# A change to a kernel

A Trainium2 kernel in raw Bass. Each change is traced through the code before it is run; then its result is given, and at the end why.

## The inputs

From the reference program:

~~~python
kernel_name = 'mk_seq_preln_d2_jaxref_r4_a6b921'
~~~

The reference program's inputs, by name, type and shape:

~~~text
L0_attn_X: float32 [2, 2048, 256]
L0_attn_Wq: float32 [256, 256]
L0_attn_Wv: float32 [256, 256]
L0_attn_q_norm_w: float32 [16, 16]
L0_attn_v_norm_w: float32 [16, 16]
L0_ffn_Wg: float32 [16, 256]
L0_ffn_bg: float32 [16]
L0_ffn_Wgu: float32 [16, 256, 512]
L0_ffn_bgu: float32 [16, 512]
L0_ffn_Wd: float32 [16, 256, 256]
L0_ffn_bd: float32 [16, 256]
L1_attn_w_down_q: float32 [128, 256]
L1_attn_w_down_kv: float32 [128, 256]
L1_attn_w_up_q: float32 [1024, 128]
L1_attn_w_up_k: float32 [1024, 128]
L1_attn_w_up_v: float32 [1024, 128]
L1_attn_w_out: float32 [256, 1024]
L1_attn_ln_scale: float32 [256]
L1_attn_ln_bias: float32 [256]
L1_ffn_gate_w: float32 [64, 256]
L1_ffn_w_gate: float32 [64, 192, 256]
L1_ffn_w_up: float32 [64, 192, 256]
L1_ffn_w_down: float32 [64, 256, 192]
~~~

## The kernel

This version passes the check below. Parts that the changes do not touch are left out, as marked.

~~~python
import numpy as np
import concourse.bass as bass
from concourse import mybir
from contextlib import ExitStack
F32 = mybir.dt.float32
F32R = mybir.dt.float32r
BF16 = mybir.dt.bfloat16
U32 = mybir.dt.uint32
ACT = mybir.ActivationFunctionType
ALU = mybir.AluOpType
X = mybir.AxisListType.X
B, L, D = 2, 2048, 256
T = B * L
P = 128
NT = T // P
# ... lines 16 to 20 left out
QB = 512
# ... lines 22 to 24 left out
E1, K1_, F1 = 64, 8, 192
CAP = 64
# ... lines 27 to 41 left out
def shape_constants():
    c = np.zeros((P, sum(w for _, w in CONST)), np.float32)
    r = np.arange(P)
    def put(name, value):
# ... lines 46 to 91 left out
class Kernel:
    def __init__(self, nc, ins, out):
        self.nc, self.ins, self.out = nc, ins, out
        self.held = []
    def build(self):
# ... lines 97 to 103 stand in the diff
        self.qT = nc.dram_tensor("qT", (PAIRS, 2, DH, L), F32)
        self.kT = nc.dram_tensor("kT", (PAIRS, 2, DH, L), F32)
        self.vT = nc.dram_tensor("vT", (PAIRS, P, KC, P), F32)
        self.o_dram = nc.dram_tensor("o_dram", (PAIRS, P, L), F32)
        self.den = nc.dram_tensor("den", (PAIRS, 2, L), F32)
        self.rden = nc.dram_tensor("rden", (2, PAIRS * 2, L), F32)
        self.xn1 = nc.dram_tensor("xn1", (T, D + E1), F32)
        with ExitStack() as keep:
            self.C = keep.enter_context(nc.sbuf_tensor("C", [P, sum(w for _, w in CONST)], F32))
            self.tri = keep.enter_context(nc.sbuf_tensor("tri", [P, P], BF16))
            self.ones_bf = keep.enter_context(nc.sbuf_tensor("ones_bf", [P, P], BF16))
            self.eps = keep.enter_context(nc.sbuf_tensor("eps", [P, 2], F32))
            with ExitStack() as xs:
                self.x = xs.enter_context(nc.sbuf_tensor("x_sb", [P, NT, D], F32))
                self.bgu0 = self.x[:].rearrange("p (e r) d -> p e (r d)", e=E0)
                self.tile_expert = xs.enter_context(nc.sbuf_tensor("tile_expert", [1, 2, ST0 + 1], U32))
                self.wgu0 = xs.enter_context(nc.sbuf_tensor("wgu0", [P, E0, DC, 2 * F0], F32))
                self.wd0 = xs.enter_context(nc.sbuf_tensor("wd0", [P, E0, DC, D], F32))
# ... lines 122 to 124 left out
            self.release()
            self.softmax_attention()
# ... lines 127 to 133 stand in the diff
                self.expert_pairs()
            self.add_odd()
# ... lines 136 to 139 left out
    def scope(self, stage):
        ctx, nc = ExitStack(), self.nc
        sb = lambda name, shape, dt=F32: ctx.enter_context(nc.sbuf_tensor(f"{stage}_{name}", shape, dt))
        ps = lambda name, shape, dt=F32: ctx.enter_context(nc.psum_tensor(f"{stage}_{name}", shape, dt))
# ... lines 144 to 151 left out
    def linear_attention(self):
        nc, ins, x = self.nc, self.ins, self.x
        ctx, sb, ps, sem = self.scope("la")
        E, K, Q = E0, K0, NT // 4
# ... lines 156 to 158 left out
        with ctx:
# ... lines 160 to 164 left out
            mv1, mv2 = sb("mv1", [P, NT, 2]), sb("mv2", [P, NT, 2])
            std1, std2 = sb("std1", [P, NT]), sb("std2", [P, NT])
            rstd1, rstd2 = sb("rstd1", [P, NT]), sb("rstd2", [P, NT])
            nb1, nb2 = sb("nb1", [P, NT]), sb("nb2", [P, NT])
# ... lines 169 to 183 left out
            xr = sb("xr", [P, 8, D])
# ... lines 185 to 199 left out
            slot = sb("slot", [P, 2, 4, K], U32)
            entry = sb("entry", [P, 2, 4, K, 2])
            cnt, ntl, endt, off, onesf = (sb(n, [P, E]) for n in ("cnt", "ntl", "endt", "off", "onesf"))
            cnti = sb("cnti", [P, E], U32)
# ... lines 204 to 208 left out
            names = ["consts", "const_ready", "weights", "norms", "router", "biases", "fill_ready", "zero_ready", "zeroed", "filled",
                     "padded", "pq_ready", "fixed", "stat_ready", "mv1_ready", "std1_ready", "rstd1_ready", "nb1_ready",
                     "xn_ready", "tq_ready", "xnT_ready", "qv_ready", "sq_ready", "qc_ready", "ss_ready", "rt_ready",
# ... lines 212 to 218 stand in the diff
            ident, causal, iota = self.const("ident"), self.const("causal"), self.const("iota")[:, 0:E]
            blocks, parity = self.const("blocks"), self.const("parity")
            block = ctx.enter_context(nc.Block())
# ... lines 222 to 229 left out
            FIRST, END = -12, NT + 10
            ps_l, ps_p = ps_o[:, D:D + 4 * E], ps_o[:, D + 4 * E:D + 8 * E]
            def tile(t):
                return 0 <= t < NT
            def kvs(t):
                return t - t // TB
            def sums(t):
# ... lines 237 to 241 left out
            def _(sp):
# ... lines 243 to 252 left out
                for q in range(1, Q):
                    load_x(q)
                sp.dma_start(wg[:], ins["router0"].rearrange("(c p) n -> p c n", p=P)).then_inc(s["router"], 16)
                sp.dma_start(bg[:], ins["bg"].partition_broadcast(P)).then_inc(s["router"], 16)
# ... lines 257 to 265 stand in the diff
                    sp.dma_start(flat[:, n:n + FILL], fill[:]).then_inc(s["filled"], 16)
                for e in range(E):
                    sp.dma_start(self.wgu0[:, e], ins["Wgu"][e].rearrange("(c p) n -> p c n", p=P))\
                        .then_inc(s["experts_in"], 16)
                    sp.dma_start(self.wd0[:, e], ins["Wd"][e].rearrange("(c p) n -> p c n", p=P))\
                        .then_inc(s["experts_in"], 16)
# ... lines 272 to 291 stand in the diff
                pool.memset(self.eps[:, 0:1], LN_EPS).then_inc(s["const_ready"], 1)
                pool.memset(self.eps[:, 1:2], RMS_EPS).then_inc(s["const_ready"], 1)
                pool.memset(self.ones_bf[:], 1.0).then_inc(s["const_ready"], 1)
                pool.memset(vn[:], 0.0).then_inc(s["padded"], 1)
                pool.memset(xr[:], 0.0).then_inc(s["zero_ready"], 1)
                pool.memset(fill[:].bitcast(U32)[:, :, 0], DROP).then_inc(s["fill_ready"], 1)
                pool.memset(fill[:, :, 1], 0.0).then_inc(s["fill_ready"], 1)
                pool.wait_ge(s["padded"], 1)
                def normed(t):
# ... lines 301 to 305 left out
                    pool.tensor_tensor(qn[:, t % 3].rearrange("p (h d) -> p h d", d=D0),
                                       qc[:, t % 2, 0:D].rearrange("p (h d) -> p h d", d=D0),
                                       factor[:, 0:H0].broadcast_to([P, H0, D0]), ALU.mult).then_inc(s["qn_ready"], 1)
# ... lines 309 to 312 left out
                    pool.tensor_tensor(vn[:, t % RV, :, 0::2, :],
                                       qc[:, t % 2, D:].rearrange("p (g r d) -> p g r d", r=2, d=D0),
                                       factor.broadcast_to([P, H0 // 2, 2, D0]), ALU.mult).then_inc(s["vn_ready"], 1)
                def add_state(t):
# ... lines 317 to 319 left out
                    if t % TB > 1:
                        pool.wait_ge(s["state_ready"], sums(t))
                    pool.tensor_tensor(state[:, (t + 1) % 2], state[:, t % 2], kvm[:, t % 2], ALU.add)\
                        .then_inc(s["state_ready"], 1)
                def scatter(t):
# ... lines 325 to 327 left out
                    pool.wait_ge(s["staged"], q + 1)
                    for k in range(K):
                        pool.indirect_dma_start(self.table0[:],
                                                bass.IndirectOffsetOnAxis(ap=slot[:, q % 2, t % 4, k:k + 1], axis=0),
                                                entry[:, q % 2, t % 4, k, :], None, bounds_check=BLOCKS0 * P - 1,
                                                oob_is_err=False).then_inc(s[f"scat{q % 2}"], 16)
# ... lines 334 to 340 left out
                for r in range(2):
                    pool.wait_ge(s[f"scat{r}"], 16 * K * NT // 2)
            @block.vector
            def _(dve):
                link = Chain(dve, s["own"])
                dve.memset(seen[:], 0.0).then_inc(s["seen_ready"], 1)
                dve.memset(onesf[:], 1.0).then_inc(s["fixed"], 1)
                dve.wait_ge(s["consts"], 16)
                dve.tensor_copy(self.tri[:], self.const("before")).then_inc(s["fixed"], 1)
# ... lines 350 to 356 left out
                def factors(q, mv, std, rstd, nb, name):
                    at4 = slice(4 * q, 4 * q + 4)
                    dve.wait_ge(s[f"std{name}_ready"], q + 1)
                    dve.reciprocal(rstd[:, at4], std[:, at4]).then_inc(s[f"rstd{name}_ready"], 1)
                    dve.wait_ge(s[f"rstd{name}_ready"], q + 1)
                    dve.scalar_tensor_tensor(nb[:, at4], mv[:, at4, 0], -1.0, rstd[:, at4], ALU.mult, ALU.mult)\
                        .then_inc(s[f"nb{name}_ready"], 1)
# ... lines 364 to 381 left out
                def update(t):
                    if t % TB != LAST:
                        dve.wait_ge(s["kv_ready"], kvs(t + 1))
                        if t > 1:
                            dve.wait_ge(s["state_ready"], sums(t - 1))
# ... lines 387 to 390 left out
                    dve.tensor_tensor(x[:, t], ps_o[:, 0:D], x[:, t], ALU.add).then_inc(s["xa_ready"], 1)
                def logits(q):
# ... lines 393 to 395 left out
                    dve.tensor_tensor(lg[:], ps_l.rearrange("p (t e) -> p t e", t=4),
                                      bg[:].unsqueeze(1).broadcast_to([P, 4, E]), ALU.add).then_inc(s["lg_ready"], 1)
                def choose(q):
# ... lines 399 to 402 left out
                    if q > 1:
                        dve.wait_ge(s[f"scat{q % 2}"], 16 * 4 * K * (q // 2))
# ... lines 405 to 412 left out
                    with nc.allow_low_precision(reason="sums of one-hot rows: 0 or 1"):
                        dve.tensor_tensor(mask[:, q % 2], hot[:, :, 0], hot[:, :, 1], ALU.add).then_inc(s["mask_ready"], 1)
                def counted(q):
                    dve.wait_ge(s["pos_ready"], q + 1)
                    dve.tensor_tensor(hotp[:], hot[:], ps_p.rearrange("p (t e) -> p t e", t=4).unsqueeze(2)
                                      .broadcast_to([P, 4, K, E]), ALU.mult).then_inc(s["pos_read"], 1)
                def place(q):
                    with nc.allow_low_precision(reason="counts up to 32"):
                        link(dve.tensor_reduce(msum[:], mask[:, q % 2].rearrange("p t e -> p e t"), X, ALU.add))
                        dve.tensor_tensor(seen[:], seen[:], msum[:], ALU.add).then_inc(s["seen_ready"], 1)
                    dve.wait_ge(s["pos_read"], q + 1)
                    link(dve.tensor_reduce(pos[:], hotp[:], X, ALU.add))
                    link(dve.scalar_tensor_tensor(slotf[:], idx[:], float(T), pos[:], ALU.mult, ALU.add))
                    dve.tensor_copy(slot[:, q % 2], slotf[:])
                    dve.tensor_copy(entry[:, q % 2].bitcast(U32)[:, :, :, 0],
                                    self.const("token")[:, 4 * q:4 * q + 4].unsqueeze(2).broadcast_to([P, 4, K]))\
                        .then_inc(s["staged"], 1)
                def split_biases():
                    dve.wait_ge(s["biases"], 16)
                    part = Chain(dve, s["bias_split"])
                    part(dve.tensor_copy(bpart[:, 0], bsrc))
                    part(dve.tensor_tensor(brest, bsrc, bpart[:, 0], ALU.subtract))
                    part(dve.tensor_copy(bpart[:, 1], brest))
                    part(dve.tensor_tensor(bsrc, brest, bpart[:, 1], ALU.subtract))
# ... lines 437 to 442 stand in the diff
                        factors(0, mv1, std1, rstd1, nb1, "1")
                        dve.wait_ge(s["norms"], 16)
                        dve.tensor_tensor(pq[:], parity.unsqueeze(1).broadcast_to([P, DC, 2]),
                                          normw[:, :, 0:1].broadcast_to([P, DC, 2]), ALU.mult).then_inc(s["pq_ready"], 1)
                        link(dve.tensor_tensor(blocksw[:], blocks.unsqueeze(1).broadcast_to([P, DC, P]),
                                               normw[:, :, 0:1].broadcast_to([P, DC, P]), ALU.mult))
# ... lines 449 to 466 left out
                    if tile(i):
                        measure(i, (s["xa_ready"], i + 1), mv2, s["mv2_ready"])
                    t = i + 10
# ... lines 470 to 476 stand in the diff
                    if tile(j - 1) and (j - 1) % 4 == 3:
                        place((j - 1) // 4)
                dve.wait_ge(s["fixed"], 2)
                dve.wait_ge(s["cnt_ready"], 1)
                link(dve.tensor_scalar(cnt[:], ps_p[:, 0:E], float(P - 1), None, ALU.add))
# ... lines 482 to 484 left out
                link(dve.tensor_tensor_scan(endt[:], onesf[:], ntl[:], 0.0, ALU.mult, ALU.add))
# ... lines 486 to 490 left out
                link(dve.tensor_reduce(texp, below, X, ALU.add))
                link(dve.tensor_scalar(self.tile_expert[:, 0], texp, float(E - 1), None, ALU.min))
# ... lines 493 to 503 left out
            def _(act):
# ... lines 505 to 556 left out
                        .then_inc(s["rt_ready"], 1)
                def routed(t):
# ... lines 559 to 565 stand in the diff
                    act.activation(xr[:, t % 8], x[:, t], ACT.Identity, bias=nb2[:, t:t + 1], scale=rstd2[:, t:t + 1])\
                        .then_inc(s["xr_ready"], 1)
# ... lines 568 to 596 left out
            def _(pe):
# ... lines 598 to 606 left out
                def positions(q):
# ... lines 608 to 611 left out
                    pe.wait_ge(s["seen_ready"], q + 1)
# ... lines 613 to 618 left out
                    pe.matmul(ps_p.rearrange("p (t e) -> p t e", e=E), self.ones_bf[:],
                              seen[:].unsqueeze(1).broadcast_to([P, 4, E]), start=False, stop=True, skip_group_check=True)\
                        .then_inc(s["pos_ready"], 1)
# ... lines 622 to 640 left out
                def outputs_T(t):
                    pe.wait_ge(s["kvm_ready"], kvs(t))
                    if t % TB > 1:
                        pe.wait_ge(s["state_ready"], sums(t))
# ... lines 645 to 686 left out
                for i in range(FIRST, END):
# ... lines 688 to 704 left out
                    if tile(j):
                        if i > 0:
                            pe.wait_ge(s["xa_ready"], min(i, NT))
                        if j >= 4 and j % 4 == 0:
                            pe.wait_ge(s["lg_ready"], j // 4)
                        if j >= 5 and j % 4 == 1:
                            pe.wait_ge(s["pos_read"], j // 4)
                        logits(j)
                    if tile(j - 1) and (j - 1) % 4 == 3:
                        pe.wait_ge(s["xa_ready"], min(i, NT))
# ... lines 715 to 718 left out
                    if tile(i - 7):
# ... lines 720 to 727 left out
                        if i - 7 == NT - 3:
                            pe.wait_ge(s["qc_ready"], NT)
                        routed(i - 7)
                    if tile(i):
# ... lines 732 to 735 left out
                        if tile(j - 1) and (j - 1) % 4 == 3:
                            pe.wait_ge(s["pos_read"], (j - 1) // 4 + 1)
                        outputs(i)
                        update(i)
                pe.wait_ge(s["seen_ready"], Q + 1)
                pe.wait_ge(s["pos_read"], Q)
                pe.matmul(ps_p[:, 0:E], self.ones_bf[:], seen[:], start=True, stop=True, skip_group_check=True)\
                    .then_inc(s["cnt_ready"], 1)
    def experts(self):
        nc = self.nc
        F, N = F0, ST0 + 1
        M = F // P
        RE, RX, RY = 12, 8, 4
        AHEAD = 6
        targets = (self.x_acc[:], self.x_odd[:])
        ctx, sb, ps, sem = self.scope("ex")
        with ctx:
# ... lines 753 to 778 left out
            def _(sp):
                sp.dma_start(bias[:], self.bias_dram[:]).then_inc(s["bias_in"], 16)
                blocks = self.table0[:].rearrange("(n p) w -> p n w", p=P)
                for i in range(N):
# ... lines 783 to 785 left out
                    sp.dma_start(ent[:, i % RE], blocks[:, bass.ds(b, 1)].squeeze(1)).then_inc(s[f"e{i % RE}"], 16)
            @block.gpsimd
            def _(pool):
# ... lines 789 to 792 left out
                def gather(i):
# ... lines 794 to 796 left out
                    pool.indirect_dma_start(xg[:, i % RX], None, self.xn_dram[:], rows(i),
                                            bounds_check=T - 1, oob_is_err=False).then_inc(s[f"g{i % RX}"], 16)
                for i in range(AHEAD):
                    gather(i)
                for i in range(N):
# ... lines 802 to 804 left out
                    pool.indirect_dma_start(targets[i % 2], rows(i), y[:, i % RY], None, bounds_check=T - 1,
                                            oob_is_err=False, compute_op=ALU.add).then_inc(s[f"scat{i % 2}"], 16)
# ... lines 807 to 811 left out
            def _(pe):
# ... lines 813 to 829 left out
                def hidden(i):
                    pe.wait_ge(s["hid_ready"], i + 1)
                    if i > 1:
                        pe.wait_ge(s["hT_ready"], i - 1)
# ... lines 834 to 836 left out
                def down(i, e):
# ... lines 838 to 842 left out
                    pe.wait_ge(s["hT_ready"], i + 1)
# ... lines 844 to 846 left out
                    m.then_inc(s["y_ready"], 1)
# ... lines 848 to 863 left out
            def _(act):
# ... lines 865 to 875 left out
                def hidden(i):
                    act.wait_ge(s["h_ready"], i + 1)
                    if i > 1:
                        act.wait_ge(s["y_ready"], i - 1)
                    act.activation(hidT[:, i % 2], ps_h[:, i % 2, 0:M * P].rearrange("p (c r) -> p c r", c=M), ACT.Copy)\
                        .then_inc(s["hT_ready"], 1)
# ... lines 882 to 884 left out
                def scaled(i):
                    act.wait_ge(s["wt_ready"], i + 1)
                    act.wait_ge(s["y_ready"], i + 1)
# ... lines 888 to 905 left out
            def _(dve):
# ... lines 907 to 922 left out
                for i in range(N):
# ... lines 924 to 926 left out
                    dve.tensor_tensor(glu[:, i % 2], gate[:, i % 2], sig[:, i % 2], ALU.mult).then_inc(s["glu_ready"], 1)
# ... lines 928 to 935 left out
    def project(self):
# ... lines 937 to 939 left out
        CH = 512
        NC = T // CH
        TC = CH // P
        QT = NT // 4
        G = W // (2 * P)
        with ctx:
# ... lines 946 to 980 left out
            acc = self.x_acc[:].rearrange("(n p) d -> p n d", p=P)
            odd = self.x_odd[:].rearrange("(n p) d -> p n d", p=P)
# ... lines 983 to 985 left out
            def _(sp):
                def load(q):
                    part = slice(q * QT, (q + 1) * QT)
                    sp.dma_start(x[:, part], acc[:, part]).then_inc(s[f"x{q}"], 16)
                    sp.dma_start(xo[:, q % 2], odd[:, part]).then_inc(s[f"x{q}"], 16)
# ... lines 991 to 998 left out
                for c in range(NC):
# ... lines 1000 to 1003 left out
                    for i in range(2 * G):
# ... lines 1005 to 1007 left out
                        sp.dma_start(dst[:, :, at], rot[:, n % 2]).then_inc(s[f"r{n % 2}_out"], 16)
                        if i % 2 == 1:
# ... lines 1010 to 1012 left out
                            sp.dma_start(dst, vo[:, t % 2].rearrange("p (g c) -> p g c", c=P))\
                                .then_inc(s[f"v{t % 2}_out"], 16)
                    sp.wait_ge(s["x_sum"], (c + 1) * TC)
                    sp.dma_start(acc[:, c * TC:(c + 1) * TC], x[:, c * TC:(c + 1) * TC]).then_inc(s["x_out"], 16)
                sp.wait_ge(s["x_out"], 16 * NC)
                for r in range(2):
                    sp.wait_ge(s[f"r{r}_out"], 16 * NC * G)
                    sp.wait_ge(s[f"v{r}_out"], 16 * NT // 2)
            @block.vector
            def _(dve):
                link = Chain(dve, s["own"])
                def statistics(q):
                    part, p = slice(q * QT, (q + 1) * QT), q % 2
# ... lines 1026 to 1034 left out
                def first_factors(q):
# ... lines 1036 to 1039 left out
                    dve.tensor_tensor(var2[:, p], var2[:, p], r1[:, p], ALU.mult).then_inc(s["var_ready"], 1)
# ... lines 1041 to 1202 left out
    def softmax_attention(self):
        nc = self.nc
        SLOTS = NQB * KC // 2
# ... lines 1206 to 1212 left out
        with ctx:
# ... lines 1214 to 1237 left out
            ps_v = ps("ps_v", [P, 2, QB])
# ... lines 1239 to 1245 left out
            def _(sp):
                def load_raw(pr, hh):
                    sp.dma_start(raw[hh][0:DH].bitcast(F32), self.qT[bass.ds(pr, 1), hh].squeeze(0)).then_inc(s[f"raw{hh}"], 16)
                    sp.dma_start(raw[hh][DH:P].bitcast(F32), self.kT[bass.ds(pr, 1), hh].squeeze(0)).then_inc(s[f"raw{hh}"], 16)
# ... lines 1250 to 1269 left out
                def store_o(pr, hh, qb):
                    sp.wait_ge(s["o_ready"], pr * (2 * NQB) + (hh * NQB + qb + 3))
                    stand_alone(sp, s["turns"])
                    sp.dma_start(self.o_dram[bass.ds(pr, 1), hh * DH:(hh + 1) * DH, qb * QB:(qb + 1) * QB].squeeze(0),
                                 o_st[0:DH, qb % 2]).then_inc(s[f"o{qb % 2}_out"], 16)
                    sp.dma_start(self.den[bass.ds(pr, 1), hh, qb * QB:(qb + 1) * QB],
                                 o_st[DH:DH + 1, qb % 2]).then_inc(s[f"o{qb % 2}_out"], 16)
# ... lines 1277 to 1313 left out
                for pr in range(1, PAIRS - 1):
                    for hh in range(2):
                        head(pr, hh, False, False)
                        ahead(pr, hh)
                        if pr * 2 + hh == H:
                            for ob in range(2):
                                sp.wait_ge(s[f"o{ob}_out"], 32 + 64 * H)
                            sp.dma_start(dn[:], self.heads_flat(self.den, 0)).then_inc(s["den"], 16)
                        if pr * 2 + hh == H + 2:
                            sp.wait_ge(s["recip"], 3)
                            for part, src in ((0, rh), (1, rl)):
                                sp.dma_start(self.heads_flat(self.rden[part], 0), src[:].bitcast(F32)).then_inc(s["rden"], 16)
# ... lines 1326 to 1328 left out
                for ob in range(2):
                    sp.wait_ge(s[f"o{ob}_out"], 32 + 32 * HEADS * NQB // 2)
                sp.wait_ge(s["rden"], 32)
            @block.gpsimd
            def _(pool):
# ... lines 1334 to 1339 left out
                def split_values(g, hh, half, i):
                    if i == 0:
                        pool.wait_ge(s[f"v{hh}"], half * 16 + 16)
# ... lines 1343 to 1381 left out
            def _(dve):
                def cut_low(base, hh, half, i):
                    if i == 0:
                        dve.wait_ge(s[f"raw{hh}"], half * 32 + 32)
# ... lines 1386 to 1397 left out
                def stabilisers(base, hh, j):
# ... lines 1399 to 1405 left out
                    dve.tensor_scalar(nmh[:, qb], mg[:], -1.0, None, ALU.mult).then_inc(s["own"], 1)
# ... lines 1407 to 1463 left out
            def _(act):
# ... lines 1465 to 1469 left out
                def output(g, qb):
                    act.wait_ge(s["pv_done"], g * SLOTS + ((qb + 1) * PER + NP))
                    act.wait_ge(s[f"o{qb % 2}_out"], g * 64 + (32 * (qb // 2) + 32))
                    act.activation(o_st[:, qb % 2], ps_v[0:DH + 1, qb % 2], ACT.Copy).then_inc(s["o_ready"], 1)
                def gather_queries(g, hh, half, qb):
                    if qb == 0:
                        act.wait_ge(s[f"kq{hh}"], half * 64 + 64)
# ... lines 1477 to 1502 left out
            def _(pe):
                pe.wait_ge(s["fixed"], 4)
                def products(base, hh, half, j):
                    qb, i = j // PER, j % PER
                    if j == 0:
                        pe.wait_ge(s[f"kq{hh}"], half * 64 + 64)
# ... lines 1509 to 1520 left out
                def scores(g, hh, half, n, j):
                    if n >= SLOTS:
                        g, half, hh, n = g + 1, half + hh, 1 - hh, n - SLOTS
# ... lines 1524 to 1575 left out
    def output_projection(self):
# ... lines 1577 to 1579 left out
        CH = 512
        NC = T // CH
        TC = CH // P
# ... lines 1583 to 1585 left out
        K = K1_
        ROUNDS = CAP // 8
        with ctx:
# ... lines 1589 to 1598 left out
            xs = sb("xs", [P, 2, TC, D])
# ... lines 1600 to 1622 left out
            ps_v = ps("ps_v", [P, CH])
# ... lines 1624 to 1631 left out
            def _(sp):
                def load(c):
# ... lines 1634 to 1636 left out
                    for part in range(2):
                        sp.dma_start(rows[part * 2 * G:(part + 1) * 2 * G, c % OB].bitcast(F32),
                                     self.rden[part, b * 2 * G:(b + 1) * 2 * G, at]).then_inc(s[f"r{c % OB}"], 16)
# ... lines 1640 to 1645 left out
                def store_rows(c):
                    sp.wait_ge(s["xn_ready"], (c + 1) * TC)
                    sp.wait_ge(s["w_ready"], c + 1)
                    sp.dma_start(self.xn1[c * CH:(c + 1) * CH].rearrange("(n p) d -> p n d", p=P), xn[:, c % 2])\
                        .then_inc(s[f"xn{c % 2}_out"], 16)
                def bring_candidates(p):
                    sp.wait_ge(s["cand_ready"], p + 1)
                    for h in range(2):
                        sp.dma_start(every[:, h, p], cand[h * E1:(h + 1) * E1, p]).then_inc(s["cand_in"], 16)
# ... lines 1655 to 1664 left out
                for part, src in ((0, rh), (1, rl)):
                    sp.dma_start(self.heads_flat(self.rden[part], B - 1), src[:].bitcast(F32)).then_inc(s["rden"], 16)
                FETCH = -(-self.WR // NC)
                for c in range(NC):
# ... lines 1669 to 1675 stand in the diff
                        sp.wait_ge(s["r_ready"], (c + 1) * G)
                        if c + OB == NC // B:
# ... lines 1678 to 1681 left out
                    if c + 2 < NC:
                        sp.wait_ge(s["xn_ready"], (c + 1) * TC)
                        sp.wait_ge(s[f"x{c % 2}_out"], 16 * (c // 2 + 1))
# ... lines 1685 to 1689 left out
                for r in range(2):
                    sp.wait_ge(s[f"x{r}_out"], 16 * NC // 2)
                    sp.wait_ge(s[f"xn{r}_out"], 16 * NC // 2)
                sp.wait_ge(s["fetched"], 32 * self.WR)
            @block.vector
            def _(dve):
                link = Chain(dve, s["own"])
                def norm(c, g):
# ... lines 1698 to 1701 left out
                    dve.tensor_tensor(oT[:, c % OB, g], oT[:, c % OB, g], ps_r[:, g % 2], ALU.mult).then_inc(s["norm_ready"], 1)
                def add(c, t):
                    dve.wait_ge(s[f"x{c % 2}"], 16 * (c // 2 + 1))
                    dve.wait_ge(s["out_ready"], c * TC + t + 1)
                    dve.tensor_tensor(xs[:, c % 2, t], ps_o[:, t % 2, 0:D], xs[:, c % 2, t], ALU.add).then_inc(s["added"], 1)
                    dve.wait_ge(s["added"], c * TC + t + 1)
                    dve.bn_stats(stats[:, t], xs[:, c % 2, t]).then_inc(s["stat"], 1)
# ... lines 1709 to 1712 left out
                def factors(c):
                    dve.wait_ge(s["std_ready"], c + 1)
                    if c > 1:
                        dve.wait_ge(s["xn_ready"], (c - 1) * TC)
                    link(dve.reciprocal(rs[:, c % 2], std[:, c % 2]))
                    dve.scalar_tensor_tensor(nb[:, c % 2], mv[:, c % 2, :, 0], -1.0, rs[:, c % 2], ALU.mult, ALU.mult)\
                        .then_inc(s["ln_ready"], 1)
                def largest(c):
                    dve.wait_ge(s["l_ready"], c + 1)
                    for t in range(TC):
                        dve.max(top[:, t], ps_l[:, t, 0:E1]).then_inc(s["top_ready"], 1)
                def chosen(c):
                    dve.wait_ge(s["top_ready"], (c + 1) * TC)
                    for t in range(TC):
                        dve.match_replace(rep[:, t], top[:, t], ps_l[:, t, 0:E1], NEG).then_inc(s["rep_ready"], 1)
# ... lines 1728 to 1731 left out
                def weigh(c):
# ... lines 1733 to 1735 left out
                    dve.scalar_tensor_tensor(val[:, :, c % 2], rep[:], NEG,
                                             self.const("left")[:, c * TC:(c + 1) * TC].unsqueeze(2).broadcast_to([P, TC, E1]),
                                             ALU.is_equal, ALU.mult).then_inc(s["val_ready"], 1)
# ... lines 1739 to 1742 left out
                    if c > 1:
                        dve.wait_ge(s[f"xn{c % 2}_out"], 16 * (c // 2))
# ... lines 1745 to 1764 left out
                for c in range(NC + 2):
# ... lines 1766 to 1778 left out
                    if c < NC:
                        factors(c)
# ... lines 1781 to 1784 left out
                for k in range(ROUNDS):
                    at = slice(8 * k, 8 * k + 8)
# ... lines 1787 to 1790 left out
                dve.tensor_copy(lists[:, 1], lists[:, 0]).then_inc(s["list_ready"], 1)
                dve.wait_ge(s["lT_ready"], 1)
                N = E1 // 2
# ... lines 1794 to 1800 stand in the diff
                    act.wait_ge(s["ln_ready"], c + 1)
                    if c > 1:
                        act.wait_ge(s[f"xn{c % 2}_out"], 16 * (c // 2))
                    for t in range(TC):
                        act.activation(xn[:, c % 2, t, 0:D], xs[:, c % 2, t], ACT.Identity, bias=nb[:, c % 2, t:t + 1],
# ... lines 1806 to 1808 left out
                for c in range(NC + 2):
                    if c >= 3 and c % 2 == 1:
# ... lines 1811 to 1814 left out
                        act.activation(vals[:, p % 2], ps_v[:], ACT.Copy).then_inc(s["v_copied"], 1)
# ... lines 1816 to 1834 left out
            def _(pe):
# ... lines 1836 to 1894 left out
                pe.transpose(ps_v[:, 0:E1], lists[:].rearrange("e h c -> e (h c)"), ident[0:E1, 0:E1]).then_inc(s["lT_ready"], 1)
# ... lines 1896 to 1898 left out
    def expert_weights(self, sp, n, done):
        e = n // 2 + n % 2 * (E1 // 2)
        sp.dma_start(self.wgu1[:, n % self.WR], self.ins["Wgu1"][e].rearrange("(c p) n -> p c n", p=P)).then_inc(done, 16)
        sp.dma_start(self.wd1[:, n % self.WR], self.ins["Wd1"][e].rearrange("(c p) n -> p c n", p=F1 // 2)).then_inc(done, 16)
    def expert_pairs(self):
        nc = self.nc
        ctx, sb, ps, sem = self.scope("ep")
        N = E1 // 2
        F = F1
        FK = F1 // 2
        RING = 8
        AHEAD = 6
# ... lines 1911 to 1917 stand in the diff
            sig = sb("sig", [P, 2, F])
            glu = sb("glu", [P, 2, F])
            hid = sb("hid", [P, 2, F])
            hidT = sb("hidT", [FK, 2, 2, P])
            y = sb("y", [P, YR, D])
            ps_t = ps("ps_t", [P, 512])
            ps_g = ps("ps_g", [P, 2, 512])
# ... lines 1925 to 1931 stand in the diff
            block = ctx.enter_context(nc.Block())
            @block.sync
            def _(sp):
                for n in range(WR, E1):
                    sp.wait_ge(s["y_ready"], (n - WR) // 2 + 1)
                    self.expert_weights(sp, n, s[f"w{n % WR}"])
            @block.gpsimd
            def _(pool):
                pool.memset(xg[:], 0.0).then_inc(s["cleared"], 1)
                pool.wait_ge(s["cleared"], 1)
                def gather(i):
# ... lines 1943 to 1945 left out
                    pool.indirect_dma_start(xg[:, i % RING], None, self.xn1[:],
                                            bass.IndirectOffsetOnAxis(ap=self.sid[:, i:i + 1], axis=0),
                                            bounds_check=T - 1, oob_is_err=False).then_inc(s[f"g{i % RING}"], 16)
                for i in range(AHEAD):
                    gather(i)
# ... lines 1951 to 1966 stand in the diff
                    pe.wait_ge(s[f"g{i % RING}"], 16 * (i // RING + 1))
                    if i > 0:
# ... lines 1969 to 1972 left out
                def gate_up(i):
# ... lines 1974 to 1980 left out
                    for c in range(DC):
                        for h in range(2):
                            m = pe.matmul(ps_g[halves[h], i % 2, 0:2 * F], xgT[:, i % 2, c, halves[h]],
                                          self.wgu1[:, (2 * i + h) % WR, c], start=c == 0, stop=c == DC - 1)
                    m.then_inc(s["g_ready"], 1)
                def hidden(i):
                    pe.wait_ge(s["hid_ready"], i + 1)
                    if i > 0:
                        pe.wait_ge(s["hT_ready"], i)
# ... lines 1990 to 1992 left out
                def down(i):
                    pe.wait_ge(s["hT_ready"], i + 1)
# ... lines 1995 to 2001 left out
                    m.then_inc(s["y_ready"], 1)
# ... lines 2003 to 2013 left out
            def _(act):
# ... lines 2015 to 2028 left out
                for i in range(N):
                    act.wait_ge(s["h_ready"], i + 1)
                    if i > 1:
                        act.wait_ge(s["y_ready"], i - 1)
                    act.activation(hidT[:, i % 2], ps_h[0:FK, 0:2 * P].rearrange("p (c r) -> p c r", c=2), ACT.Copy)\
                        .then_inc(s["hT_ready"], 1)
                    if i + 1 < N:
                        sigmoid(i + 1)
                    if i + 2 < N:
# ... lines 2038 to 2044 stand in the diff
            def _(dve):
                def activate(i):
# ... lines 2047 to 2050 left out
                    dve.tensor_tensor(glu[:, i % 2], g, sig[:, i % 2], ALU.mult).then_inc(s["glu_ready"], 1)
                    dve.wait_ge(s["glu_ready"], i + 1)
                    dve.tensor_tensor(hid[:, i % 2], u, glu[:, i % 2], ALU.mult).then_inc(s["hid_ready"], 1)
                activate(0)
                for i in range(N):
                    if i + 1 < N:
# ... lines 2057 to 2063 stand in the diff
        nc = self.nc
        ctx, sb, ps, sem = self.scope("ao")
        QUARTERS = 4
        with ctx:
            even = sb("even", [P, NT, D])
            odd = sb("odd", [P, NT, D])
            s = {n: sem(n) for n in "in0 in1 in2 in3 added stored".split()}
            block = ctx.enter_context(nc.Block())
            def part(q, of=None):
                tiles = slice(q * NT // QUARTERS, (q + 1) * NT // QUARTERS)
                return tiles if of is None else of.rearrange("(n p) d -> p n d", p=P)[:, tiles]
# ... lines 2075 to 2082 stand in the diff
                sp.wait_ge(s["stored"], 16 * QUARTERS)
            @block.vector
            def _(dve):
                for q in range(QUARTERS):
                    dve.wait_ge(s[f"in{q}"], 32)
                    dve.tensor_tensor(even[:, part(q)], even[:, part(q)], odd[:, part(q)], ALU.add)\
                        .then_inc(s["added"], 1)
def kernel(L0_attn_X, L0_attn_Wq, L0_attn_Wv, L0_attn_q_norm_w, L0_attn_v_norm_w, L0_ffn_Wg, L0_ffn_bg,
# ... lines 2091 to 2095 left out
    def halves(w):
        w = np.asarray(w).reshape(H * HALF // P, P // HALF, HALF, 2, P).transpose(0, 3, 1, 2, 4).reshape(H * DH, P)
        return w.T
# ... lines 2099 to 2127 left out
~~~

## The check

Each version is built for the chip and then run in the instruction-level simulator with its race detector on. The run must end, and the outputs must be finite and agree with the reference within bounds. A version can fail by a data race, a semaphore race, a deadlock, NaN or inf, wrong values, a read of memory that it has not written, or a refusal by the build. The simulator fills memory that was never written with NaN and refuses most reads of bytes that still belong to an earlier tile. The race detector takes semaphore waits and drains, with what follows from them, as order. Queue order serves between TensorE's matmuls and transposes, except in the row-tile case below; on another engine it does not order a compute instruction's write after an earlier compute instruction's read, whatever the distance. It also counts as data races, when nothing orders them, two engines on one PSUM bank and 32-partition quadrant, reads included; two matmuls from different row tiles of one tiling mode into one bank and quadrant; and two Pool instructions in which different Q7 cores both read or both write the same 16 partitions, the cores being counted from each operand's start partition. A wait on an engine's compute instruction covers its earlier compute instructions. Most reads of SBUF or PSUM bytes last written under another tensor's name are refused, padding included.

## Change 1, to the kernel above

~~~diff
--- before.py
+++ after.py
@@ -97,7 +97,8 @@
         nc = self.nc
         self.x_acc = nc.dram_tensor("x_acc", (T, D), F32)
         self.x_odd = nc.dram_tensor("x_odd", (T, D), F32)
-        self.out_odd = nc.dram_tensor("out_odd", (T, D), F32)
+        self.sums = nc.dram_tensor("sums", (2 * T + 1, D), F32)
+        self.acc = (self.sums[0:T], self.sums[T + 1:2 * T + 1])
         self.xn_dram = nc.dram_tensor("xn_dram", (T, D), F32)
         self.bias_dram = nc.dram_tensor("bias_dram", (3, E0, D), BF16)
         self.table0 = nc.dram_tensor("table0", (BLOCKS0 * P, 2), F32)
@@ -127,7 +128,7 @@
             with ExitStack() as moe1:
                 self.WR = 18
                 self.sid = moe1.enter_context(nc.sbuf_tensor("sid", [P, E1 // 2], U32))
-                self.sid_up = moe1.enter_context(nc.sbuf_tensor("sid_up", [CAP, E1 // 2], U32))
+                self.put = moe1.enter_context(nc.sbuf_tensor("put", [P, E1 // 2], U32))
                 self.wgu1 = moe1.enter_context(nc.sbuf_tensor("wgu1", [P, self.WR, DC, 2 * F1], F32))
                 self.wd1 = moe1.enter_context(nc.sbuf_tensor("wd1", [F1 // 2, self.WR, 2, D], F32))
                 self.output_projection()
@@ -212,7 +213,7 @@
                      "rr_ready", "qn_ready", "vn_ready", "q_ready", "a_ready", "at_ready", "oT_ready", "oTs_ready", "o_ready",
                      "xa_ready", "kv_ready", "kvm_ready", "state_ready", "mv2_ready", "std2_ready", "rstd2_ready",
                      "nb2_ready", "xr_ready", "t2_ready", "xrT_ready", "l_ready", "lg_ready", "own", "mask_ready",
-                     "pos_ready", "pos_read", "seen_ready", "staged", "scat0", "scat1", "cnt_ready", "x_out", "xr0_out", "xr1_out",
+                     "pos_ready", "pos_read", "seen_ready", "staged", "scat0", "scat1", "cnt_ready", "xa0_out", "xa1_out", "xr0_out", "xr1_out",
                      "bias_split", "bias_out", "experts_in"]
             names += [f"x{q}" for q in range(Q)]
             s = {n: sem(n) for n in names}
@@ -257,9 +258,10 @@
                 sp.wait_ge(s["bias_split"], 5)
                 sp.dma_start(self.bias_dram[:].rearrange("k e n -> e k n"), bpart).then_inc(s["bias_out"], 16)
                 sp.wait_ge(s["zero_ready"], 1)
-                for acc in (self.x_odd, self.out_odd):
+                for acc in (self.x_odd[:], self.acc[1]):
                     for n in range(0, NT, 8):
-                        sp.dma_start(acc[:].rearrange("(n p) d -> p n d", p=P)[:, n:n + 8], xr[:]).then_inc(s["zeroed"], 16)
+                        sp.dma_start(acc.rearrange("(n p) d -> p n d", p=P)[:, n:n + 8], xr[:]).then_inc(s["zeroed"], 16)
+                sp.dma_start(self.sums[T:T + 1], xr[0:1, 0]).then_inc(s["zeroed"], 16)
                 sp.wait_ge(s["fill_ready"], 2)
                 flat = self.table0[:].rearrange("(p n) w -> p n w", p=P)
                 for n in range(0, BLOCKS0, FILL):
@@ -272,20 +274,22 @@
                 acc = self.x_acc[:].rearrange("(n p) d -> p n d", p=P)
                 rows = self.xn_dram[:].rearrange("(n p) d -> p n d", p=P)
                 def load_bias(q):
-                    sp.wait_ge(s["x_out"], 16 * (q + 1))
+                    sp.wait_ge(s[f"xa{q % 2}_out"], 16 * (q // 2 + 1))
                     for e in (2 * q, 2 * q + 1):
                         sp.dma_start(self.bgu0[:, e], ins["bgu"][e].partition_broadcast(P)).then_inc(s["experts_in"], 16)
                 for q in range(Q):
                     sp.wait_ge(s["xa_ready"], 4 * q + 4)
-                    sp.dma_start(acc[:, 4 * q:4 * q + 4], x[:, 4 * q:4 * q + 4]).then_inc(s["x_out"], 16)
+                    sp.dma_start(acc[:, 4 * q:4 * q + 4], x[:, 4 * q:4 * q + 4]).then_inc(s[f"xa{q % 2}_out"], 16)
                     sp.wait_ge(s["xr_ready"], 4 * q + 4)
                     sp.dma_start(rows[:, 4 * q:4 * q + 4], xr[:, q % 2 * 4:q % 2 * 4 + 4]).then_inc(s[f"xr{q % 2}_out"], 16)
-                    load_bias(q)
+                    if q > 0:
+                        load_bias(q - 1)
+                load_bias(Q - 1)
                 sp.wait_ge(s["bias_out"], 16)
-                sp.wait_ge(s["zeroed"], 16 * 2 * NT // 8)
+                sp.wait_ge(s["zeroed"], 16 * (2 * NT // 8 + 1))
                 sp.wait_ge(s["experts_in"], 48 * E)
-                sp.wait_ge(s["x_out"], 16 * Q)
                 for r in range(2):
+                    sp.wait_ge(s[f"xa{r}_out"], 16 * Q // 2)
                     sp.wait_ge(s[f"xr{r}_out"], 16 * Q // 2)
             @block.gpsimd
             def _(pool):
@@ -437,6 +441,8 @@
                     part(dve.tensor_copy(bpart[:, 2], bsrc))
                 for i in range(FIRST, END):
                     j = i - 8
+                    if i == NT:
+                        factors(Q - 1, mv2, std2, rstd2, nb2, "2")
                     if i == FIRST:
                         for t in range(4):
                             measure(t, (s["x0"], 16), mv1, s["mv1_ready"])
@@ -470,7 +476,7 @@
                     if tile(t) and t > 3 and t % 4 == 3:
                         factors(t // 4, mv1, std1, rstd1, nb1, "1")
                     t = i - 2
-                    if tile(t) and t % 4 == 3:
+                    if tile(t) and t % 4 == 3 and t < NT - 1:
                         factors(t // 4, mv2, std2, rstd2, nb2, "2")
                     if tile(j) and j % 4 == 3:
                         choose(j // 4)
@@ -559,7 +565,7 @@
                     q = t // 4
                     act.wait_ge(s["nb2_ready"], q + 1)
                     if t == 0:
-                        act.wait_ge(s["zeroed"], 16 * 2 * NT // 8)
+                        act.wait_ge(s["zeroed"], 16 * (2 * NT // 8 + 1))
                     if t >= 8:
                         act.wait_ge(s[f"xr{q % 2}_out"], 16 * (q // 2))
                         act.wait_ge(s["t2_ready"], t - 7)
@@ -1669,7 +1675,7 @@
                     for n in range(FETCH):
                         fetch(c * FETCH + n)
                     sp.wait_ge(s["added"], (c + 1) * TC)
-                    sp.dma_start(self.out[c * CH:(c + 1) * CH].rearrange("(n p) d -> p n d", p=P), xs[:, c % 2])\
+                    sp.dma_start(self.acc[0][c * CH:(c + 1) * CH].rearrange("(n p) d -> p n d", p=P), xs[:, c % 2])\
                         .then_inc(s[f"x{c % 2}_out"], 16)
                     if c + OB < NC:
                         sp.wait_ge(s["out_ready"], (c + 1) * TC)
@@ -1794,7 +1800,9 @@
                 for h in range(2):
                     half = slice(h * CAP, (h + 1) * CAP)
                     dve.tensor_scalar(self.sid[half], ps_v[half, h * N:(h + 1) * N], -1.0, float(T), ALU.mult, ALU.add)
-                dve.tensor_scalar(self.sid_up[:], ps_v[0:CAP, N:2 * N], -1.0, float(T), ALU.mult, ALU.add)
+                for h in range(2):
+                    half = slice(h * CAP, (h + 1) * CAP)
+                    dve.tensor_scalar(self.put[half], ps_v[half, h * N:(h + 1) * N], -1.0, float(T + h * (T + 1)), ALU.mult, ALU.add)
             @block.scalar
             def _(act):
                 def xn_tiles(c):
@@ -1911,7 +1919,6 @@
         YR = 4
         WR = self.WR
         halves = (slice(0, CAP), slice(CAP, 2 * CAP))
-        targets = (self.out, self.out_odd[:])
         with ctx:
             xg = sb("xg", [P, RING, D + E1])
             xgT = sb("xgT", [P, 2, DC, P])
@@ -1925,7 +1932,7 @@
             ps_h = ps("ps_h", [P, 512])
             ps_y = ps("ps_y", [P, 2, 512])
             names = ["turns", "cleared", "t_ready", "xT_ready", "g_ready", "sig_ready", "glu_ready", "hid_ready", "h_ready",
-                     "hT_ready", "y_ready", "y0_ready", "y1_ready", "scat0", "scat1"]
+                     "hT_ready", "y_ready", "y0_ready", "y1_ready", "scat"]
             names += [f"g{r}" for r in range(RING)] + [f"w{r}" for r in range(WR)]
             s = {n: sem(n) for n in names}
             ident = self.const("ident")
@@ -1951,16 +1958,14 @@
                 for i in range(N):
                     for h in range(2):
                         pool.wait_ge(s[f"y{h}_ready"], i + 1)
-                        if i > 0:
-                            pool.wait_ge(s[f"scat{h}"], 16 * i)
-                        to = (self.sid[0:CAP], self.sid_up[:])[h][:, i:i + 1]
-                        pool.indirect_dma_start(targets[h], bass.IndirectOffsetOnAxis(ap=to, axis=0),
-                                                y[halves[h], i % YR], None, bounds_check=T - 1, oob_is_err=False,
-                                                compute_op=ALU.add).then_inc(s[f"scat{h}"], 16)
+                    if i > 0:
+                        pool.wait_ge(s["scat"], 16 * i)
+                    pool.indirect_dma_start(self.sums[:], bass.IndirectOffsetOnAxis(ap=self.put[:, i:i + 1], axis=0),
+                                            y[:, i % YR], None, bounds_check=2 * T, oob_is_err=False,
+                                            compute_op=ALU.add).then_inc(s["scat"], 16)
                     if i + AHEAD < N:
                         gather(i + AHEAD)
-                for h in range(2):
-                    pool.wait_ge(s[f"scat{h}"], 16 * N)
+                pool.wait_ge(s["scat"], 16 * N)
             @block.tensor
             def _(pe):
                 def tokens(i):
@@ -2038,7 +2043,7 @@
                         tokens(i + 2)
                     act.wait_ge(s["y_ready"], i + 1)
                     if i >= YR:
-                        act.wait_ge(s["scat1"], 16 * (i - YR + 1))
+                        act.wait_ge(s["scat"], 16 * (i - YR + 1))
                     act.activation(y[halves[1], i % YR], ps_y[halves[1], i % 2, 0:D], ACT.Identity,
                                    scale=xg[halves[1], i % RING, D + N + i:D + N + i + 1]).then_inc(s["y1_ready"], 1)
             @block.vector
@@ -2057,7 +2062,7 @@
                         activate(i + 1)
                     dve.wait_ge(s["y_ready"], i + 1)
                     if i >= YR:
-                        dve.wait_ge(s["scat0"], 16 * (i - YR + 1))
+                        dve.wait_ge(s["scat"], 16 * (i - YR + 1))
                     dve.tensor_scalar(y[halves[0], i % YR], ps_y[halves[0], i % 2, 0:D],
                                       xg[halves[0], i % RING, D + i:D + i + 1], None, ALU.mult).then_inc(s["y0_ready"], 1)
     def add_odd(self):
@@ -2075,8 +2080,8 @@
             @block.sync
             def _(sp):
                 for q in range(QUARTERS):
-                    sp.dma_start(even[:, part(q)], part(q, self.out)).then_inc(s[f"in{q}"], 16)
-                    sp.dma_start(odd[:, part(q)], part(q, self.out_odd[:])).then_inc(s[f"in{q}"], 16)
+                    sp.dma_start(even[:, part(q)], part(q, self.acc[0])).then_inc(s[f"in{q}"], 16)
+                    sp.dma_start(odd[:, part(q)], part(q, self.acc[1])).then_inc(s[f"in{q}"], 16)
                 for q in range(QUARTERS):
                     sp.wait_ge(s["added"], q + 1)
                     sp.dma_start(part(q, self.out), even[:, part(q)]).then_inc(s["stored"], 16)
~~~

### Trace

1. The diff in order.
- Build: `out_odd` goes. `sums`, (2T+1, D) = 8193 rows, arrives, with `self.acc` = rows 0..4095 and rows 4097..8192.
- Build: `sid_up` [64, 32] becomes `put` [128, 32] U32.
- Linear attention: `x_out` becomes `xa0_out` and `xa1_out`. The zeroing targets `acc[1]`, plus one DMA for row T. `load_bias` is delayed by one step of q and the end waits change.
- Linear attention, DVE: `factors(Q - 1, mv2...)` moves from i=33 to the head of i=32. ACT's `zeroed` count grows.
- Output projection: rows go to `acc[0]` and `put` is computed.
- Expert pairs: two scatters become one, with semaphore `scat`.
- `add_odd` reads `acc[0]` and `acc[1]`.

2. Zeroing. NT = 4096/128 = 32. `range(0, NT, 8)` gives 4 DMAs for each of two targets, 8 in all, plus one for `self.sums[T:T + 1]`, so 9. The waits are `16 * (2 * NT // 8 + 1)` = 144 on SP and on ACT. 9·16 = 144, the full total, so the shared semaphore leaves no ambiguity. The source `xr[0:1, 0]` is [1, 256], as is the destination. It is written by the Pool memset behind `zero_ready`. ACT's first write of `xr` in `routed(0)` follows the 144 wait, so the extra read of `xr` is covered.

3. Is every row of `sums` written before the accumulate? Rows 0..4095 come from the projection store, whose end waits are `x{r}_out` at `16 * NC // 2`. Row 4096 and rows 4097..8192 come from the zeroing. That makes 8193 rows, the whole tensor. The two slices do not overlap.

4. The split of `x_out`. Q = 8. Does `load_bias(q)` still wait for the store that reads x[:, 4q:4q+4]?
- q=0: store 0 goes on xa0, with no bias load.
- q=1: store 1 goes on xa1, then `load_bias(0)` waits xa0 >= 16. Only store 0 has used xa0.
- q=4: store 4 goes on xa0, then `load_bias(3)` waits xa1 >= 32. Stores 1 and 3 are the only ones issued on xa1, and store 1 was already waited for by `load_bias(1)`.
- End: q=7 calls `load_bias(6)`, which waits xa0 >= 64. Then `load_bias(7)` waits xa1 >= 64.

Each wait asks for everything issued so far on its semaphore, so no later DMA can fill the count. This is the warning in the Trainium skill's DMA page about two DMAs in flight sharing a semaphore. The end waits `16 * Q // 2` = 64 match four stores each.

5. Overwriting x. The bias load covers experts 2q and 2q+1. `experts_in` at 48·E gives three DMAs per expert, and the view `(e r)` with two experts per four tiles needs E0 = 16, r = 2. The bytes are therefore x tiles 4q..4q+3. Their reader `routed` is covered by `xr_ready` >= 4q+4, which SP waits for before that load, now even earlier relative to it. The DVE statistics precede `nb2`, hence `xr`. The delay only weakens the pressure. SP's new wait is on a DMA already issued, so no engine cycle arises from it.

6. The moved `factors(7)`. It issues a wait `std2_ready` >= 8 at the head of DVE's i=32. `measure(i, (s["xa_ready"], i + 1), mv2, ...)` for i=31 is issued in iteration 31, so all 32 statistics are ahead of it on DVE. Does ACT's last std2 need anything that DVE issues in or after i=32?
- At i=32 (j=24) PE asks for `xa_ready` 32 and `lg_ready` 6. `xa_ready` 32 was issued by i=31, since `measure(31)` waits for it. `lg_ready` 6 is logits(5), for tiles up to 23; `choose(5)` stands at j=23, i=31, and needs those logits.
- positions(5) wants `seen_ready` 6: one from the memset and five from place(0..4). place(4) stands at j-1=19, i=28, which is past.
- The wait for `pos_read` beside `outputs(i)` stands under `tile(i)`, false at 32.
- At i=33 (j=25) PE asks for `pos_read` 6, which DVE gives in its i=32 body. That would close a cycle only if ACT's std2(7) stood behind a PE product of i=33.

ACT's loop is left out, so its exact place is not visible. The old call at i=33 shows only that std2(7) was reachable then. Since its input is finished at i=31, a place by ACT's i=32 is natural. This stays the residual doubt.

7. Counts of the moved call: factors(6) runs at i=29 and factors(7) at i=32, and `t < NT - 1` removes the old one at t=31. So `rstd2_ready` and `nb2_ready` still reach 8 in order. `rstd2` and `nb2` are [P, NT], with no slot reuse. `factors` does not use `link`, so the `own` count is unaffected.

8. `put`. The transpose gives partition h·64+c, column e. `dve.tensor_copy(lists[:, 1], lists[:, 0])` makes both halves alike. The pair is experts i and i+32, matching columns `h * N:(h + 1) * N`, as for `sid`. With v = T − token, h=0 gives `token`. For h=1 the constant is 4096 + 4097 = 8193, giving 4097 + token, which is row `token` of `acc[1]`. All values are below 2^24, so fp32 is exact. The PSUM reads are at partitions 0 and 64 with matching SBUF outputs, legal for DVE, and follow `lT_ready`.

9. Empty slots, v=0. For h=0 the index is 4096: inside the bound 2T, the scrap row. For h=1 it is 8193 > 8192, dropped. Several empties of h=0 repeat row 4096 in one DMA. The Trainium skill's DMA page says a repeated index in one accumulating scatter keeps one addend. No one reads row 4096, since both `acc` slices leave it out, so on the chip the loss would reach no output. The data there is finite, as `xg` is cleared first. Real tokens are unique: within an expert by the list, across the halves by the offset.

10. Scatter order. Trip 0 waits y0 and y1 >= 1, then issues DMA 0. Trip 1 waits `scat` >= 16 before DMA 1. Trip 31 waits 496, and the end waits 512. There is one DMA in flight, so accumulates into common rows never overlap and no count is ambiguous. The y ring: at i=4 ACT and DVE wait `scat` >= 16·1, meaning DMA 0 has read slot 0. At i=31 they wait 448 = DMAs 0..27, the last user of slot 3 being 27. For its scatter, Pool's trip i needs y of i, whose writers need DMA i−4, and DMA i−1, issued a trip earlier, so no cycle.

11. The gather still uses `sid` with T−1. Its left-out waits are not visible, but they lie in unchanged lines. No printed line names `scat0` or `scat1` in this scope, nor `sid_up` or `out_odd`.

12. `add_odd`: it reads both slices after Pool's 512 wait. `self.out` is now written only here, all four quarters = 4096 rows, with `stored` at 64. `part` calls `.rearrange` on APs, which the slices are. `self.sums` does not meet the local `sums(t)`. SBUF per partition is equal: 128 bytes for `put` as for `sid_up`.

13. Weighing. No count, row index or order among the printed lines fails. The riskiest new access is the single accumulating scatter over `sums`, closed by `pool.wait_ge(s["scat"], 16 * i)` and the 4097-row offset. The one remaining risk is a deadlock through DVE's earlier wait for `std2_ready` 8, should ACT's unseen order put it late. The forecast is a pass.

Verdict before the run: it passes the check (chance of passing: 83 in 100).

### Result

The version passed the check.

## Why change 1 passed

A near version failed with a semaphore race:

~~~text
SemaphoreRace: SP (I-130) waits for semaphore $157 la_x_out >= 16, which can be met by SP (I-122) (incremented it to 16) and also by SP (I-126) (incremented it to 32): on hardware the wait may pass after either.
~~~

From that version to this one:

~~~diff
--- before.py
+++ after.py
@@ -214,5 +214,5 @@
                      "xa_ready", "kv_ready", "kvm_ready", "state_ready", "mv2_ready", "std2_ready", "rstd2_ready",
                      "nb2_ready", "xr_ready", "t2_ready", "xrT_ready", "l_ready", "lg_ready", "own", "mask_ready",
-                     "pos_ready", "pos_read", "seen_ready", "staged", "scat0", "scat1", "cnt_ready", "x_out", "xr0_out", "xr1_out",
+                     "pos_ready", "pos_read", "seen_ready", "staged", "scat0", "scat1", "cnt_ready", "xa0_out", "xa1_out", "xr0_out", "xr1_out",
                      "bias_split", "bias_out", "experts_in"]
             names += [f"x{q}" for q in range(Q)]
@@ -275,10 +275,10 @@
                 rows = self.xn_dram[:].rearrange("(n p) d -> p n d", p=P)
                 def load_bias(q):
-                    sp.wait_ge(s["x_out"], 16 * (q + 1))
+                    sp.wait_ge(s[f"xa{q % 2}_out"], 16 * (q // 2 + 1))
                     for e in (2 * q, 2 * q + 1):
                         sp.dma_start(self.bgu0[:, e], ins["bgu"][e].partition_broadcast(P)).then_inc(s["experts_in"], 16)
                 for q in range(Q):
                     sp.wait_ge(s["xa_ready"], 4 * q + 4)
-                    sp.dma_start(acc[:, 4 * q:4 * q + 4], x[:, 4 * q:4 * q + 4]).then_inc(s["x_out"], 16)
+                    sp.dma_start(acc[:, 4 * q:4 * q + 4], x[:, 4 * q:4 * q + 4]).then_inc(s[f"xa{q % 2}_out"], 16)
                     sp.wait_ge(s["xr_ready"], 4 * q + 4)
                     sp.dma_start(rows[:, 4 * q:4 * q + 4], xr[:, q % 2 * 4:q % 2 * 4 + 4]).then_inc(s[f"xr{q % 2}_out"], 16)
@@ -289,6 +289,6 @@
                 sp.wait_ge(s["zeroed"], 16 * (2 * NT // 8 + 1))
                 sp.wait_ge(s["experts_in"], 48 * E)
-                sp.wait_ge(s["x_out"], 16 * Q)
                 for r in range(2):
+                    sp.wait_ge(s[f"xa{r}_out"], 16 * Q // 2)
                     sp.wait_ge(s[f"xr{r}_out"], 16 * Q // 2)
             @block.gpsimd
~~~

The place most easily broken is SP's reuse of x as `bgu0`. `load_bias(q - 1)` now runs after store q has been issued, so two x stores can be in flight when the wait for the earlier one is reached.

With one `x_out`, `load_bias(0)` waits for 16 after stores 0 and 1 have both been issued. That fits the message: SP I-130 waits for `la_x_out >= 16`, which I-122 or I-126 can meet. They are likely stores 0 and 1. The Trainium skill's DMA page gives the same rule: two DMAs in flight on one semaphore let the later one's early increments fill the count. On a chip (not run), that wait could then pass before store 0 has finished.

In the kernel before the change, `load_bias(q)` came after store q and before store q + 1, with only the `xr` store between, on another semaphore. It waited for `16 * (q + 1)`, every x store issued so far, so the single semaphore was safe.

Here `s[f"xa{q % 2}_out"]` separates neighbours. At q=1 the wait is xa0 >= 16, with only store 0 on xa0. At q=4 it is xa1 >= 32, with stores 1 and 3. At q=7 it is xa0 >= 64, with stores 0, 2, 4 and 6; the last call waits for xa1 >= 64. Each wait asks for the full count issued on its semaphore.

The trace in hindsight. The forecast was right. Step 4 decided it: it ran q=0, 1, 4 and 7, found every wait equal to all increments issued on its semaphore, and named the rule about two DMAs sharing one.

Recounted and right: 9·16 = 144 zeroing increments; offset 4096 + 4097 = 8193; bound 2T = 8192; 448 for `scat` at i=31, covering DMAs 0..27.

Step 6 rested on left-out lines: ACT's place for std2(7), and where DVE calls `counted`. The simulator run settles that doubt, since no deadlock occurred. That an addition lost at row 4096 in step 9 would reach no output on the chip rests on the printed slices, which leave the row out.

To carry over. When a wait on a DMA's completion is moved past the issue of the next DMA on the same semaphore, compare the waited count with everything issued by then; if it is smaller, check that each DMA left uncounted is ordered after those counted, or has a separate semaphore.
